# A change to a kernel

A Trainium2 kernel in Tile for eight cores. Each change is traced through the code before it is run; then its result is given, and at the end why.

## The inputs

From the reference program:

~~~python
kernel_name = 'mk_decoder_preln_d1_seqx_r4_27b6a4'
~~~

The reference program's inputs, by name, type and shape, before any split over the cores:

~~~text
x: bfloat16 [64, 128, 256]
ctx_1024: bfloat16 [64, 128, 256]
fside_Bx1xSxS2_0: bfloat16 [64, 1, 128, 128]
L0_attn_Wq: bfloat16 [256, 256]
L0_attn_bq: bfloat16 [256]
L0_attn_Wk: bfloat16 [256, 256]
L0_attn_bk: bfloat16 [256]
L0_attn_Wv: bfloat16 [256, 256]
L0_attn_bv: bfloat16 [256]
L0_attn_Wo: bfloat16 [256, 256]
L0_attn_bo: bfloat16 [256]
L0_xattn_Wq: bfloat16 [1024, 256]
L0_xattn_Wk: bfloat16 [1024, 256]
L0_xattn_Wv: bfloat16 [1024, 256]
L0_xattn_Wo: bfloat16 [256, 1024]
L0_ffn_w1: bfloat16 [1024, 256]
L0_ffn_b1: bfloat16 [1024]
L0_ffn_w2: bfloat16 [256, 1024]
L0_ffn_b2: bfloat16 [256]
~~~

## The kernel

This version passes the check below. Parts that the changes do not touch are left out, as marked.

~~~python
import numpy as np
from concourse import bass, mybir
from concourse.libnrt import PhysicalAddress
from concourse.replica_groups import get_dma_mask_from_physical, logical_to_physical_core_id
dt = mybir.dt
AF = mybir.ActivationFunctionType
ALU = mybir.AluOpType
AX = mybir.AxisListType
BF, F32, F16 = dt.bfloat16, dt.float32, dt.float16
B = 8
MAGIC = 1536.0
CORES = ("core_a", "core_b", "hbm")
def input_shard_spec():
    return {
        "x": (CORES, None, None),
        "ctx_1024": (CORES, None, None),
        "fside_Bx1xSxS2_0": (CORES, None, None, None),
    }
class View:
    def __init__(self, tile, arr, p0, p1, chain):
        self.tile, self.arr, self.p0, self.p1, self.chain = tile, arr, p0, p1, chain
    @property
    def shape(self):
        return (self.p1 - self.p0,) + self.arr.shape[1:]
    def __getitem__(self, idx):
        t = idx if isinstance(idx, tuple) else (idx,)
        a, b, _ = t[0].indices(self.p1 - self.p0)
        return View(self.tile, self.arr[(slice(None),) + t[1:]], self.p0 + a, self.p0 + b, self.chain + [("__getitem__", (idx,), {})])
    def rearrange(self, pattern, **sizes):
        lhs, rhs = [_groups(s) for s in pattern.split("->")]
        known = dict(sizes)
        for g, n in zip(lhs, self.arr.shape):
            rest = 1
            for x in g:
                rest *= known.get(x, 1)
            for x in g:
                if x not in known:
                    known[x] = n // rest
        shape = []
        for g in rhs:
            n = 1
            for x in g:
                n *= known[x]
            shape.append(n)
        return View(self.tile, self.arr.reshape(shape), self.p0, self.p1, self.chain + [("rearrange", (pattern,), sizes)])
    def unsqueeze(self, i):
        return View(self.tile, np.expand_dims(self.arr, i), self.p0, self.p1, self.chain + [("unsqueeze", (i,), {})])
    def to_broadcast(self, shape):
        return View(self.tile, np.broadcast_to(self.arr, (1,) + tuple(shape[1:])), self.p0, self.p1, self.chain + [("to_broadcast", (shape,), {})])
    def real(self):
        r = self.tile.get()
        for m, a, k in self.chain:
            r = getattr(r, m)(*a, **k)
        return r
    def region(self):
        u = np.unique(self.arr)
        return (self.p0, self.p1, int(u[0]), int(u[-1]), u)
# ... lines 58 to 70 left out
def _overlap(a, b):
    if a[0] >= b[1] or b[0] >= a[1] or a[2] > b[3] or b[2] > a[3]:
        return False
    if len(a[4]) == a[3] - a[2] + 1 and len(b[4]) == b[3] - b[2] + 1:
        return True
    return bool(np.intersect1d(a[4], b[4], assume_unique=True).size)
class Lazy:
    def __init__(self, make, shape, dtype, key=None, slots=0, psum=False):
        self.make, self.shape, self.dtype, self.key, self.slots, self.psum = make, list(shape), dtype, key, slots, psum
        self.obj = None
        self.acc = []
        self.left = 0
        self.done = 0
    def get(self):
        if self.obj is None:
            self.obj = self.make()
        return self.obj
    def full(self):
        n = 1
        for x in self.shape[1:]:
            n *= x
        return View(self, np.arange(n).reshape([1] + self.shape[1:]), 0, self.shape[0], [])
    def __getitem__(self, idx):
        return self.full()[idx]
class Pool_:
    def __init__(self, rec, pool, bufs, psum=False, lazy=True):
        self.rec, self.pool, self.bufs, self.psum, self.lazy = rec, pool, bufs, psum, lazy
    def tile(self, shape, dtype, name, tag=None, bufs=None):
        kw = {"name": name}
        if tag:
            kw["tag"] = tag
        if bufs:
            kw["bufs"] = bufs
        make = lambda: self.pool.tile(shape, dtype, **kw)
        if not self.lazy:
            t = Lazy(make, shape, dtype, psum=self.psum)
            t.get()
            return t
        return Lazy(make, shape, dtype, (id(self), tag or name), bufs or self.bufs, self.psum)
def _res(x):
    if isinstance(x, View):
        return x.real()
    if isinstance(x, Lazy):
        return x.get()
    return x
LAT = {"PE": 240.0, "ACT": 190.0, "DVE": 145.0, "POOL": 130.0, "DMA": 0.0}
PATIENCE = 300.0
class Recorder:
    def __init__(self):
        self.on = False
        self.ops = []
        self.prio = 0.0
        self.event = 0
    def engine(self, name, real):
        rec = self
        class E:
            def __getattr__(self, meth):
                def call(*a, **k):
                    if rec.on:
                        return rec.add(name, real, meth, a, k)
                    return getattr(real, meth)(*[_res(x) for x in a], **{q: _res(x) for q, x in k.items()})
                return call
        return E()
    def arrives(self, view, t):
        self.ops.append(dict(eng="DMA", calls=[], reads=[], writes=[view], dur=t, prio=-1e9, ev=-1))
    def add(self, eng, real, meth, a, k):
        writes, reads = [], []
        names = ["out"] if "out" in k else []
# ... lines 139 to 149 left out
        if eng == "PE" and last and last["eng"] == "PE" and last["ev"] == self.event and last["writes"][0].tile is writes[0].tile:
# ... lines 151 to 160 left out
    def either(self, *alts):
        if not self.on:
            return getattr(alts[0][1], alts[0][2])(**{q: _res(x) for q, x in alts[0][3].items()})
        o = None
        for eng, real, meth, k in alts:
            self.add(eng, real, meth, (), k)
            p = self.ops.pop()
            if o is None:
                o = dict(p, eng=None, alts={})
            o["alts"][eng] = (p["dur"], p["calls"])
        self.ops.append(o)
    @staticmethod
    def mode(k):
        l = k.get("lhsT")
        return l is not None and l.shape[0] == 64
    def cost(self, eng, meth, a, k, writes, reads):
# ... lines 177 to 181 left out
        ps = any(r.tile.psum for r in reads)
# ... lines 183 to 193 left out
        if eng == "DVE":
# ... lines 195 to 203 left out
            elif sb and meth in ("tensor_scalar", "tensor_copy"):
                r *= 4 if small else 2
            elif sb and meth == "tensor_tensor" and small:
                r *= 2
            return 65 + n / r + 59 * ptr
        if meth == "tensor_scalar":
            return 175 + (1.47 if ptr > 1 else 1.1) * n
        if k.get("op") == ALU.pow:
            return 330
        return 110 + 2.15 * n
    def schedule(self, free0, win):
        ops = self.ops
        deps = [set() for _ in ops]
        tiles = set()
        for i, o in enumerate(ops):
            seen = {}
            for v, wr in [(v, False) for v in o["reads"]] + [(v, True) for v in o["writes"]]:
                if not isinstance(v, View):
                    continue
                t = v.tile
                reg = v.region()
                for j, jw, jreg in t.acc:
                    if (wr or jw) and j != i and _overlap(reg, jreg):
                        deps[i].add(j)
                seen.setdefault(id(t), (t, []))[1].append((i, wr, reg))
            for t, l in seen.values():
                t.acc += l
                t.left += 1
                tiles.add(t)
        n = len(ops)
        users = [[] for _ in ops]
        cnt = [len(d) for d in deps]
        for i, d in enumerate(deps):
            for j in d:
                users[j].append(i)
        otiles = []
        for o in ops:
            s = {}
            for v in o["reads"] + o["writes"]:
                if isinstance(v, View) and v.tile.key is not None:
                    s[id(v.tile)] = v.tile
            otiles.append(list(s.values()))
# ... lines 246 to 251 left out
        def offer(i):
            for e in ops[i].get("alts") or [ops[i]["eng"]]:
                avail[e].append(i)
# ... lines 255 to 257 left out
        def finish(i, s):
# ... lines 259 to 261 left out
            for u in users[i]:
                same = ops[u]["eng"] == o["eng"]
                lat = LAT[o["eng"]] if not same or o["eng"] in ("DVE", "ACT") else 0.0
                if same and o["eng"] == "PE" and not any(isinstance(v, View) and v.tile.psum and v.tile in [w.tile for w in o["writes"]] for v in ops[u]["reads"]):
                    lat = 0.0
                ready[u] = max(ready[u], e + lat)
                cnt[u] -= 1
                if cnt[u] == 0:
                    offer(u)
            for t in otiles[i]:
                t.left -= 1
                t.done = max(t.done, e + LAT[o["eng"]])
                if t.left == 0:
                    slots[t.key].append(t.done)
# ... lines 276 to 279 left out
        while left:
            best = None
            for e in free:
                cand = []
                for i in avail[e]:
                    s = max(free[e], ready[i])
                    ok = True
                    for t in otiles[i]:
                        if id(t) not in held:
                            fl = slots.setdefault(t.key, [0.0] * t.slots)
                            if not fl:
                                ok = False
                                break
                            s = max(s, min(fl))
                    if ok and "alts" in ops[i]:
                        first = next(iter(ops[i]["alts"]))
                        if e != first and max(free[first], ready[i]) <= s + PATIENCE:
                            continue
                    if ok:
# ... lines 299 to 311 left out
            for t in otiles[i]:
                if id(t) not in held:
                    held.add(id(t))
                    fl = slots[t.key]
                    fl.remove(min(fl))
            free[e] = finish(i, s)
            left -= 1
        order = sorted((i for i in range(n) if ops[i]["calls"]), key=lambda i: (start[i], i))
        self.end = max(free.values())
        return order, start
    def emit(self, order):
        for i in order:
            for real, meth, a, k in self.ops[i]["calls"]:
                getattr(real, meth)(*[_res(x) for x in a], **{q: _res(x) for q, x in k.items()})
def kernel(tc, ins, outs):
    nc = tc.nc
    rec = Recorder()
    V, S, P, T = rec.engine("DVE", nc.vector), rec.engine("ACT", nc.scalar), rec.engine("POOL", nc.gpsimd), rec.engine("PE", nc.tensor)
    SY = rec.engine("SP", nc.sync)
    out = outs[0]
    pools = []
    def pool(name, bufs, space=None):
        cm = tc.tile_pool(name=name, bufs=bufs, **({"space": space} if space else {}))
        p = cm.__enter__()
        pools.append(cm)
        return p
    rconst = pool("const", 1)
    const = Pool_(rec, rconst, 1, lazy=False)
    wk = Pool_(rec, pool("wk", 3), 3)
    st = Pool_(rec, pool("st", 6), 6)
    big = Pool_(rec, pool("big", 2, bass.MemoryType.PSUM), 2, psum=True)
    sm = Pool_(rec, pool("sm", 4, bass.MemoryType.PSUM), 4, psum=True)
    mid_cm = tc.tile_pool(name="mid", bufs=1)
    mid = Pool_(rec, mid_cm.__enter__(), 1, lazy=False)
    def load(name, shape, ap, eng=SY, dtype=BF):
        t = (const if shape[0] == 1 or shape[1] * (shape[2] if len(shape) > 2 else 1) < 64 else mid).tile(shape, dtype, name=name)
        eng.dma_start(out=t[:], in_=ap)
        return t
    x_sb = mid.tile([128, B, 256], BF, name="x_sb")
# ... lines 351 to 355 left out
    def load_t(name, shape, ap, pl=mid):
        t = pl.tile(shape, BF, name=name)
        SY.dma_start_transpose(out=t[:], in_=ap[:, :])
        return t
# ... lines 360 to 365 left out
    W = {}
# ... lines 367 to 373 left out
    W["oT"] = load_t("xWoT", [128, 8, 256], ins["L0_xattn_Wo"])
    w1T = load_t("w1T", [128, 2, 1024], ins["L0_ffn_w1"], const)
    w2T = load_t("w2T", [128, 8, 256], ins["L0_ffn_w2"], const)
    W["w1T"] = w1T
    b1 = load("b1", [128, 8], col("L0_ffn_b1"))
    b2 = load("b2", [1, 256], row("L0_ffn_b2"))
    S.preload_act_table_set("natural_log_exp_and_others")
    def make_ident(name, dtype):
        t = const.tile([128, 128], dtype, name=name)
        P.memset(t[:], 1.0)
        P.affine_select(out=t[:], in_=t[:], pattern=[[-1, 128]], compare_op=ALU.is_equal, fill=0.0, base=0, channel_multiplier=1)
        return t
    ident = make_ident("ident", BF)
    ident16 = make_ident("ident16", F16)
    ident32 = make_ident("ident32", F32)
    cmask = const.tile([128, 128], F32, name="cmask")
    P.memset(cmask[:], 0.0)
    P.affine_select(out=cmask[:], in_=cmask[:], pattern=[[-1, 128]], compare_op=ALU.is_ge, fill=-1e30, base=0, channel_multiplier=1)
    ones1 = const.tile([1, 128], BF, name="ones1")
    V.memset(ones1[:], 1.0)
    ones1f = const.tile([1, 128], F32, name="ones1f")
    V.memset(ones1f[:], 1.0)
    nc3 = const.tile([128, 3], F32, name="nc3")
    V.memset(nc3[:, 0:2], -1.0)
    V.memset(nc3[:, 2:3], -0.25)
    magic = const.tile([128, 1], F32, name="magic")
    V.memset(magic[:], MAGIC)
    mhalf = const.tile([128, 1], F32, name="mhalf")
    V.memset(mhalf[:], -0.5)
    eps = const.tile([128, 1], F32, name="eps")
    V.memset(eps[:], 1e-5)
    def xcopy(dst, src):
        rec.either(("ACT", nc.scalar, "copy", dict(out=dst, in_=src)), ("DVE", nc.vector, "tensor_copy", dict(out=dst, in_=src)))
    def transposes(dst, blocks, idn, dtype, evac):
        n = len(blocks)
        ps = sm.tile([128, 1024], dtype, name="tp", tag="sm")
        for i, blk in enumerate(blocks):
            T.transpose(ps[:, i * 128:(i + 1) * 128], blk, idn[:])
        src = ps[:, 0:n * 128]
        if len(dst.shape) == 3:
            src = src.rearrange("p (n f) -> p n f", n=n)
        xcopy(dst, src)
    def ln_stats(mv, src):
        s6 = st.tile([128, 6], F32, name="s6")
        V.bn_stats(out=s6[:], in_=src)
        V.bn_aggr(out=mv, in_=s6[:])
    def rstd(dst, var):
        S.activation(dst, var, AF.Ln, bias=eps[:, 0:1])
        S.activation(dst, dst, AF.Exp, scale=-0.5)
    def rstd_p(dst, var):
        P.tensor_scalar(out=dst, in0=var, scalar1=1e-5, scalar2=1.0, op0=ALU.add, op1=ALU.mult)
        P.tensor_tensor(out=dst, in0=dst, in1=mhalf[:, 0:1], op=ALU.pow)
    def nbias(dst, mean, rs, eng=P):
        if eng is V:
            V.scalar_tensor_tensor(out=dst, in0=mean, scalar=-1.0, in1=rs, op0=ALU.mult, op1=ALU.mult)
        else:
            P.tensor_scalar(out=dst, in0=mean, scalar1=rs, scalar2=-1.0, op0=ALU.mult, op1=ALU.mult)
    def ln_apply(dst, src, rs, nbv, eng=P):
        k = dict(out=dst, in0=src, scalar1=rs, scalar2=nbv, op0=ALU.mult, op1=ALU.add)
        if eng is None:
            rec.either(("POOL", nc.gpsimd, "tensor_scalar", k), ("DVE", nc.vector, "tensor_scalar", k))
        else:
            eng.tensor_scalar(**k)
    mv1 = const.tile([128, B, 2], F32, name="mv1")
    rs1 = const.tile([128, B], F32, name="rs1")
    nb1 = const.tile([128, B], F32, name="nb1")
    xn = mid.tile([128, B, 256], BF, name="xn")
    xnT = mid.tile([128, 2, B * 128], BF, name="xnT")
    def ln1(lo, hi):
        hs = slice(lo, hi)
        for b in range(lo, hi):
            ln_stats(mv1[:, b, :], x_sb[:, b, :])
        rstd(rs1[:, hs], mv1[:, hs, 1])
        nbias(nb1[:, hs], mv1[:, hs, 0], rs1[:, hs], V)
        for b in range(lo, hi):
            ln_apply(xn[:, b, :], x_sb[:, b, :], rs1[:, b:b + 1], nb1[:, b:b + 1], V if b < 2 else None)
    def ln1_t(lo, hi):
        n = hi - lo
        ps = sm.tile([128, 2, n * 128], BF, name="tp", tag="sm")
        for k in range(2):
            for i in range(n):
                T.transpose(ps[:, k, i * 128:(i + 1) * 128], xn[:, lo + i, k * 128:(k + 1) * 128], ident[:])
        xcopy(xnT[:, :, lo * 128:hi * 128], ps[:])
    G = mid.tile([128, 2, 256], BF, name="G")
    Wvo = mid.tile([128, 2, 256], BF, name="Wvo")
    u_sb = const.tile([128, 2], F32, name="u_sb")
    v_sb = const.tile([128, 2], BF, name="v_sb")
    c_sb = const.tile([1, 1], BF, name="c_sb")
    bvo = const.tile([1, 256], BF, name="bvo")
    bvo_b = mid.tile([128, 256], F32, name="bvo_b")
    b2_b = const.tile([128, 256], F32, name="b2_b")
    xb = mid.tile([128, B, 256], F32, name="xb")
    def fold(dst, lt, rt):
        ps = sm.tile([128, 512], F32, name="gp", tag="sm")
        for m in range(2):
            for j in range(2):
                T.matmul(ps[:, m * 256:(m + 1) * 256], lhsT=lt[:, j, m * 128:(m + 1) * 128], rhs=rt[:, j, :], start=(j == 0), stop=(j == 1))
        xcopy(dst[:].rearrange("p a b -> p (a b)"), ps[:])
    def fold_qk():
        fold(G, WqT, WkT)
        ps = sm.tile([128, 512], F32, name="up", tag="sm")
# ... lines 475 to 482 left out
        S.copy(out=u_sb[:], in_=ps[:, 0:2])
        S.copy(out=v_sb[:], in_=ps[:, 2:4])
        S.copy(out=c_sb[:], in_=ps[0:1, 4:5])
    def fold_vo():
        fold(Wvo, WvT, Wo)
        ps = sm.tile([128, 512], F32, name="up", tag="sm")
        for j in range(2):
            T.matmul(ps[0:1, 256:512], lhsT=bv[:, j:j + 1], rhs=Wo[:, j, :], start=(j == 0), stop=(j == 1))
        V.tensor_tensor(out=bvo[:], in0=ps[0:1, 256:512], in1=bo[:], op=ALU.add)
        bps = sm.tile([128, 512], F32, name="bvo_ps", tag="sm")
        T.matmul(bps[:, 0:256], lhsT=ones1[:], rhs=bvo[:], start=True, stop=True)
        S.copy(out=bvo_b[:], in_=bps[:, 0:256])
    def mk_b2():
        bps = sm.tile([128, 512], F32, name="b2_ps", tag="sm")
        T.matmul(bps[:, 0:256], lhsT=ones1[:], rhs=b2[:], start=True, stop=True)
        xcopy(b2_b[:], bps[:, 0:256])
    def mk_xb(b):
        P.tensor_tensor(out=xb[:, b, :], in0=x_sb[:, b, :], in1=bvo_b[:], op=ALU.add)
    rr = const.tile([128, B], F32, name="rr")
    TT = mid.tile([128, 2, B * 128], BF, name="TT")
    Vp = mid.tile([128, B, 256], BF, name="Vp")
    def proj(lo, hi):
        n = (hi - lo) * 128
        for m in range(2):
            ps = sm.tile([128, 512], F32, name="Tp", tag="sm")
            for j in range(2):
                T.matmul(ps[:, 0:n], lhsT=G[:, j, m * 128:(m + 1) * 128], rhs=xnT[:, j, lo * 128:hi * 128], start=(j == 0), stop=(j == 1))
            rec.either(("ACT", nc.scalar, "activation", dict(out=TT[:, m, lo * 128:hi * 128], in_=ps[:, 0:n], func=AF.Identity, bias=u_sb[:, m:m + 1])),
                       ("DVE", nc.vector, "tensor_scalar", dict(out=TT[:, m, lo * 128:hi * 128], in0=ps[:, 0:n], scalar1=u_sb[:, m:m + 1], scalar2=None, op0=ALU.add)))
        rrp = sm.tile([128, 512], F32, name="rrp", tag="sm")
        for i in range(hi - lo):
            b = lo + i
            for j in range(2):
                T.matmul(rrp[:, i:i + 1], lhsT=xnT[:, j, b * 128:(b + 1) * 128], rhs=v_sb[:, j:j + 1], start=(j == 0), stop=False)
            T.matmul(rrp[:, i:i + 1], lhsT=ones1[:], rhs=c_sb[:], start=False, stop=True)
        S.activation(rr[:, lo:hi], rrp[:, 0:hi - lo], AF.Copy, scale=1.0 / 16.0)
    def projv(b2):
        ps = sm.tile([128, 512], F32, name="Vpp", tag="sm")
        for bb in range(2):
            b = b2 * 2 + bb
            for j in range(2):
                T.matmul(ps[:, bb * 256:(bb + 1) * 256], lhsT=xnT[:, j, b * 128:(b + 1) * 128], rhs=Wvo[:, j, :], start=(j == 0), stop=(j == 1))
        xcopy(Vp[:, b2 * 2:b2 * 2 + 2, :].rearrange("p a b -> p (a b)"), ps[:])
    Vx = mid.tile([128, B, 16, 65], BF, name="Vx")
    P.memset(Vx[:, :, :, 64:65], 1.0)
    kTs, qTs, x2Ts = {}, {}, {}
    def kpart(b, h):
        if h == 0:
            kTs[b] = wk.tile([128, 8, 128], BF, name="kT", bufs=6)
        ps = sm.tile([128, 512], F32, name="kp", tag="sm")
        for e in range(4):
            ee = 4 * h + e
            for j in range(2):
                T.matmul(ps[:, e * 128:(e + 1) * 128], lhsT=W["kT"][:, j, ee * 128:(ee + 1) * 128], rhs=ctxT[:, j, b * 128:(b + 1) * 128], start=(j == 0), stop=(j == 1))
        xcopy(kTs[b][:, 4 * h:4 * h + 4, :].rearrange("p a b -> p (a b)"), ps[:])
    def vpart(b, h):
        ps = sm.tile([128, 512], F32, name="vp", tag="sm")
        for j in range(2):
            T.matmul(ps[:], lhsT=ctxT[:, j, b * 128:(b + 1) * 128], rhs=W["vT"][:, j, h * 512:(h + 1) * 512], start=(j == 0), stop=(j == 1))
        xcopy(Vx[:, b, 8 * h:8 * h + 8, 0:64], ps[:].rearrange("p (h d) -> p h d", h=8))
    def qpart(b, h):
        if h == 0:
            qTs[b] = wk.tile([128, 8, 128], BF, name="qT")
        ps = sm.tile([128, 512], F32, name="qp", tag="sm")
        for e in range(4):
            ee = 4 * h + e
            for j in range(2):
                T.matmul(ps[:, e * 128:(e + 1) * 128], lhsT=W["qT"][:, j, ee * 128:(ee + 1) * 128], rhs=x2Ts[b][:, j, :], start=(j == 0), stop=(j == 1))
        xcopy(qTs[b][:, 4 * h:4 * h + 4, :].rearrange("p a b -> p (a b)"), ps[:])
    x1 = mid.tile([128, B, 256], F32, name="x1")
    x2 = const.tile([128, B, 256], F32, name="x2")
    xn3T = const.tile([128, 2, B * 128], F16, name="xn3T")
    amax = const.tile([128, B], F32, name="amax")
    def self_steps(b):
        bs = slice(b * 128, (b + 1) * 128)
        ps = sm.tile([128, 512], F32, name="rawp", tag="sm")
        for j in range(2):
            T.matmul(ps[:, 0:128], lhsT=TT[:, j, bs], rhs=xnT[:, j, bs], start=(j == 0), stop=(j == 1))
        raw = wk.tile([128, 128], F32, name="raw")
        rec.either(("ACT", nc.scalar, "activation", dict(out=raw[:], in_=ps[:, 0:128], func=AF.Identity, bias=rr[:, b:b + 1], scale=1.0 / 16.0)),
                   ("DVE", nc.vector, "tensor_scalar", dict(out=raw[:], in0=ps[:, 0:128], scalar1=1.0 / 16.0, scalar2=rr[:, b:b + 1], op0=ALU.mult, op1=ALU.add)))
        yield
        nm = st.tile([128, 3], F32, name="nm")
        wsc = wk.tile([128, 128], F32, name="wsc")
        V.tensor_tensor_reduce(out=wsc[:], in0=raw[:], in1=cmask[:], op0=ALU.add, op1=ALU.max, scale=1.0, scalar=-1e30, accum_out=nm[:, 0:1])
        c64 = wk.tile([128, 64], F32, name="c64")
        crs = wk.tile([128, 32], F32, name="crs")
        r4 = raw[:].rearrange("p (a c) -> p a c", c=4)
        c2 = c64[:].rearrange("p (a c) -> p a c", c=2)
        P.tensor_tensor(out=c2, in0=r4[:, :, 0:2], in1=r4[:, :, 2:4], op=ALU.add)
        P.tensor_tensor(out=crs[:], in0=c2[:, :, 0], in1=c2[:, :, 1], op=ALU.add)
        yield
        m8 = wk.tile([128, 64], F32, name="m8")
        work = wk.tile([128, 128], F32, name="work")
        cur = raw
        for it in range(8):
            V.max(out=m8[:, it * 8:(it + 1) * 8], in_=cur[:])
            if it < 7:
                V.match_replace(out=work[:], in_to_replace=m8[:, it * 8:(it + 1) * 8], in_values=cur[:], imm_value=-1e30)
                cur = work
            yield
        V.tensor_reduce(out=nm[:, 2:3], in_=crs[:], axis=AX.X, op=ALU.max)
        P.tensor_scalar(out=nm[:, 1:2], in0=m8[:, 0:1], scalar1=0.0, scalar2=1.0, op0=ALU.max, op1=ALU.mult)
        sp = wk.tile([128, 128], F32, name="sp")
        V.scalar_tensor_tensor(out=sp[:], in0=raw[:], scalar=m8[:, 63:64], in1=raw[:], op0=ALU.is_ge, op1=ALU.mult)
        nb = st.tile([128, 3], F32, name="nb")
        P.tensor_tensor(out=nb[:], in0=nm[:], in1=nc3[:], op=ALU.mult)
        yield
        z = st.tile([128, 3], F32, name="z")
        pw = wk.tile([128, 128], BF, name="pw")
        psx = wk.tile([128, 128], BF, name="psx")
        pc = wk.tile([128, 32], BF, name="pc")
        S.activation(pw[:], wsc[:], AF.Exp, bias=nb[:, 0:1], accum_out=z[:, 0:1])
        S.activation(psx[:], sp[:], AF.Exp, bias=nb[:, 1:2], accum_out=z[:, 1:2])
        S.activation(pc[:], crs[:], AF.Exp, bias=nb[:, 2:3], scale=0.25, accum_out=z[:, 2:3])
        yield
        rz = st.tile([128, 3], F32, name="rz")
        V.reciprocal(out=rz[:], in_=z[:])
        A = wk.tile([128, 128], BF, name="A")
        A1 = wk.tile([128, 128], F32, name="A1")
        A2 = wk.tile([128, 128], F32, name="A2")
        A3 = wk.tile([128, 128], F32, name="A3")
        P.tensor_scalar(out=A1[:], in0=pw[:], scalar1=rz[:, 0:1], scalar2=1.0 / 3.0, op0=ALU.mult, op1=ALU.mult)
        P.tensor_scalar(out=A2[:], in0=psx[:], scalar1=rz[:, 1:2], scalar2=1.0 / 3.0, op0=ALU.mult, op1=ALU.mult)
        P.tensor_scalar(out=A3[:].rearrange("p (a c) -> p a c", c=4), in0=pc[:].unsqueeze(2).to_broadcast([128, 32, 4]), scalar1=rz[:, 2:3], scalar2=1.0 / 12.0,
                        op0=ALU.mult, op1=ALU.mult)
        P.tensor_tensor(out=A1[:], in0=A1[:], in1=A2[:], op=ALU.add)
        P.tensor_tensor(out=A[:], in0=A1[:], in1=A3[:], op=ALU.add)
        yield
        AT = wk.tile([128, 128], BF, name="AT")
        transposes(AT[:], [A[:]], ident, BF, S)
        yield
        po = sm.tile([128, 512], F32, name="avp", tag="sm")
        T.matmul(po[:, 0:256], lhsT=AT[:], rhs=Vp[:, b, :], start=True, stop=True)
        V.tensor_tensor(out=x1[:, b, :], in0=po[:, 0:256], in1=xb[:, b, :], op=ALU.add)
        yield
        mv = st.tile([128, 2], F32, name="l2mv")
        ln_stats(mv[:], x1[:, b, :])
        yield
        rs = st.tile([128, 1], F32, name="l2rs")
        rstd_p(rs[:], mv[:, 1:2])
        yield
        nbv = st.tile([128, 1], F32, name="l2nb")
        nbias(nbv[:], mv[:, 0:1], rs[:])
        xo = wk.tile([128, 256], BF, name="l2xo")
        ln_apply(xo[:], x1[:, b, :], rs[:, 0:1], nbv[:, 0:1], None)
        yield
        x2Ts[b] = wk.tile([128, 2, 128], BF, name="x2T")
        transposes(x2Ts[b][:], [xo[:, k * 128:(k + 1) * 128] for k in range(2)], ident, BF, S)
    NSELF = 20
    Sp, NM, PX, PT, CN = {}, {}, {}, {}, {}
    def s_part(y):
        b, g = y // 2, y % 2
        sp_ = Sp[y] = big.tile([128, 2, 4, 128], F32, name="sps", tag="big")
        for par in range(2):
            T.matmul(sp_[:, par], lhsT=ident[:], rhs=mask_sb[:, b, :].unsqueeze(1).to_broadcast([128, 4, 128]), start=True, stop=False, skip_group_check=True)
        for j in range(4):
            for par in range(2):
                pr = slice(par * 64, par * 64 + 64)
                T.matmul(sp_[:, par, j, :], lhsT=qTs[b][pr, 4 * g + j, :], rhs=kTs[b][pr, 4 * g + j, :], start=False, stop=False, skip_group_check=True)
        NM[y] = st.tile([128, 8], BF, name="negm")
        V.tensor_reduce(out=NM[y][:], in_=sp_[:].rearrange("p a j k -> p (a j) k"), axis=AX.X, op=ALU.max, negate=True)
    def e_part(y):
        sp_ = Sp.pop(y)
        for par in range(2):
            T.matmul(sp_[:, par], lhsT=ident[:], rhs=NM[y][:, 4 * par:4 * par + 4].unsqueeze(2).to_broadcast([128, 4, 128]), start=False, stop=True, skip_group_check=True)
        PX[y] = wk.tile([128, 2, 4, 128], BF, name="px", bufs=2)
        S.activation(PX[y][:], sp_[:], AF.Exp)
    def t_part(y):
        PT[y] = wk.tile([128, 2, 4, 128], BF, name="pt")
        px = PX.pop(y)
        transposes(PT[y][:].rearrange("p a j k -> p (a j) k"), [px[:, i // 4, i % 4, :] for i in range(8)], ident, BF, S)
    def pv(y):
        b, g = y // 2, y % 2
        if g == 0:
            CN[b] = wk.tile([128, 16, 64], BF, name="cn")
        for q in range(2):
            op = sm.tile([128, 512], F32, name="ops", tag="sm")
            for i in range(4):
                hh = 4 * q + i
                par, j = hh % 2, hh // 2
                T.matmul(op[:, i * 65:i * 65 + 65], lhsT=PT[y][:, par, j, :], rhs=Vx[:, b, 8 * g + hh, :], start=True, stop=True)
            ov = op[:, 0:260].rearrange("p (h d) -> p h d", d=65)
            rz = st.tile([128, 4], F32, name="rzx")
            V.reciprocal(out=rz[:], in_=ov[:, :, 64])
            V.tensor_tensor(out=CN[b][:, 8 * g + 4 * q:8 * g + 4 * q + 4, :], in0=ov[:, :, 0:64],
                            in1=rz[:].unsqueeze(2).to_broadcast([128, 4, 64]), op=ALU.mult)
    WP = {}
    def out_half(b, g):
        cT = wk.tile([128, 4, 128], BF, name="cTh")
        cnf = CN[b][:].rearrange("p h d -> p (h d)")
        transposes(cT[:], [cnf[:, (4 * g + e) * 128:(4 * g + e + 1) * 128] for e in range(4)], ident, BF, S)
        if g == 0:
            WP[b] = sm.tile([128, 512], F32, name="wop", tag="sm")
        for e in range(4):
            T.matmul(WP[b][:, 0:256], lhsT=cT[:, e, :], rhs=W["oT"][:, 4 * g + e, :], start=(g == 0 and e == 0), stop=(g == 1 and e == 3))
        if g == 1:
            V.tensor_tensor(out=x2[:, b, :], in0=WP[b][:, 0:256], in1=x1[:, b, :], op=ALU.add)
    def out_steps(b):
        bs = slice(b * 128, (b + 1) * 128)
        if b < B - 1:
            cT = wk.tile([128, 8, 128], BF, name="cT")
            cnf = CN[b][:].rearrange("p h d -> p (h d)")
            transposes(cT[:], [cnf[:, e * 128:(e + 1) * 128] for e in range(8)], ident, BF, S)
        yield
        if b < B - 1:
            po = sm.tile([128, 512], F32, name="wop", tag="sm")
            for e in range(8):
                T.matmul(po[:, 0:256], lhsT=cT[:, e, :], rhs=W["oT"][:, e, :], start=(e == 0), stop=(e == 7))
            V.tensor_tensor(out=x2[:, b, :], in0=po[:, 0:256], in1=x1[:, b, :], op=ALU.add)
        yield
        mv = st.tile([128, 2], F32, name="l3mv")
        ln_stats(mv[:], x2[:, b, :])
        rs = st.tile([128, 1], F32, name="l3rs")
        (rstd if b >= B - 2 else rstd_p)(rs[:], mv[:, 1:2])
        yield
        nbv = st.tile([128, 1], F32, name="l3nb")
        nbias(nbv[:], mv[:, 0:1], rs[:], V if b >= B - 2 else P)
        xo = wk.tile([128, 256], F16, name="l3xo")
        ln_apply(xo[:], x2[:, b, :], rs[:, 0:1], nbv[:, 0:1], V if b >= B - 2 else None)
        yield
        V.tensor_reduce(out=amax[:, b:b + 1], in_=xo[:], axis=AX.X, op=ALU.max, apply_absolute_value=True)
        transposes(xn3T[:, :, bs], [xo[:, k * 128:(k + 1) * 128] for k in range(2)], ident16, F16, S)
    def part_max(dst, src):
        ps = sm.tile([128, 512], F32, name="pmx", tag="sm")
        T.transpose(ps[0:1, 0:128], src, ident32[:])
        t1 = st.tile([1, 1], F32, name="t1")
        V.tensor_reduce(out=t1[:], in_=ps[0:1, 0:128], axis=AX.X, op=ALU.max)
        return t1
    def bcast(dst, src, op=None, const_=0.0, mul=1.0):
        ps = sm.tile([128, 512], F32, name="bcp", tag="sm")
        T.matmul(ps[:, 0:1], lhsT=ones1f[:], rhs=src, start=True, stop=True)
        V.tensor_scalar(out=dst, in0=ps[:, 0:1], scalar1=const_, scalar2=mul, op0=ALU.max, op1=ALU.mult)
    wsc_ = const.tile([128, 2], F32, name="wsc_")
    winv = const.tile([128, 2], F32, name="winv")
    wm = const.tile([128, 2], F32, name="wm")
    wmx = const.tile([128, 2, 4], F32, name="wmx")
    def wmax(i):
        f = (w1T, w2T)[i][:].rearrange("p a b -> p (a b)")
        for c in range(4):
            V.tensor_reduce(out=wmx[:, i, c:c + 1], in_=f[:, c * 512:(c + 1) * 512], axis=AX.X, op=ALU.max, apply_absolute_value=True)
    def quant_w():
        V.tensor_reduce(out=wm[:], in_=wmx[:], axis=AX.X, op=ALU.max)
        for i in range(2):
            t1 = part_max(None, wm[:, i:i + 1])
            bcast(wsc_[:, i:i + 1], t1[:], const_=1e-6, mul=1.0 / 127.0)
        V.reciprocal(out=winv[:], in_=wsc_[:])
        for i, w in enumerate((w1T, w2T)):
            tq = wk.tile([128, 2048], F16, name="tq", bufs=2)
            for c in range(4):
                f = lambda t: t[:].rearrange("p a b -> p (a b)")[:, c * 512:(c + 1) * 512]
                P.tensor_scalar(out=tq[:, c * 512:(c + 1) * 512], in0=f(w), scalar1=winv[:, i:i + 1], scalar2=MAGIC, op0=ALU.mult, op1=ALU.add)
                P.tensor_scalar(out=f(w), in0=tq[:, c * 512:(c + 1) * 512], scalar1=-MAGIC, scalar2=1.0, op0=ALU.add, op1=ALU.mult)
    gx_mine, gh_mine = (const.tile([1, 16], F32, name=n) for n in ("gx_mine", "gh_mine"))
    gx_all, gh_all = (const.tile([1, 8, 16], F32, name=n) for n in ("gx_all", "gh_all"))
    ev = []
    def at(t, fn, *a):
        ev.append((t, len(ev), fn, a))
    at(-30, ln1, 0, 1)
    at(-29, fold_qk)
    at(-28, ln1_t, 0, 1)
    at(-27, proj, 0, 1)
    at(-7.45, ln1, 1, 2)
    at(-7.44, ln1_t, 1, 2)
    at(-7.43, proj, 1, 2)
    at(-6.9, wmax, 0)
    at(-6.9, wmax, 1)
    at(-6.2, fold_vo)
    for b in range(B):
        at(-6.1 + b * 0.8, mk_xb, b)
    at(-6.0, projv, 0)
    at(-5.9, ln1, 2, 4)
    at(-5.8, ln1_t, 2, 4)
    at(-5.7, proj, 2, 4)
    at(-3.5, projv, 1)
    at(-4.0, ln1, 4, 8)
    at(-3.0, ln1_t, 4, 8)
    at(-2.6, proj, 4, 8)
    at(-2.0, projv, 2)
    at(-1.5, projv, 3)
    at(9.5, quant_w)
    at(9.6, mk_b2)
    def clear_exchange():
        for t, n in ((gx_all, 128), (gh_all, 128), (gx_mine, 16), (gh_mine, 16)):
            v = t[:] if n == 16 else t[:].rearrange("p a b -> p (a b)")
            P.tensor_scalar(out=v, in0=amax[0:1, 4:5].to_broadcast([1, n]), scalar1=0.0, scalar2=0.0, op0=ALU.max, op1=ALU.min)
    at(13.5, clear_exchange)
    for g in range(2):
        at(2 * (B - 1) + g + 1.5, out_half, B - 1, g)
    for b in range(B):
        g = self_steps(b)
        s0 = 2 * b - 8.4 if b else -7.5
        for i in range(NSELF):
            at(s0 + i * (0.32 if b else 0.25), next, g, None)
        for h in range(2):
            at(2 * b - 4 + h * 0.5, kpart, b, h)
            at(2 * b - 3 + h * 0.5, vpart, b, h)
            at(2 * b - 1.6 + h * 0.1, qpart, b, h)
        g = out_steps(b)
        for i, t in enumerate((3.5, 4.1, 4.5, 4.9, 5.3)):
            at(2 * b + t, next, g, None)
    for y in range(2 * B):
        at(y - 1, s_part, y)
        at(y - 0.2, e_part, y)
        at(y + 0.6, t_part, y)
        at(y + 1.4, pv, y)
    for view, t in ((x_sb[:, 0:2, :], 3400.0), (x_sb[:, 2:4, :], 3800.0), (x_sb[:, 4:8, :], 4600.0), (WqT[:], 5200.0), (WkT[:], 5800.0), (bq[:], 6000.0), (bk[:], 6100.0),
                    (WvT[:], 6700.0), (Wo[:], 7000.0), (ctxT[:], 9300.0), (W["kT"][:], 11600.0), (bv[:], 11800.0), (bo[:], 11900.0), (W["vT"][:], 14100.0), (W["qT"][:], 16400.0),
                    (mask_sb[:], 17900.0), (W["oT"][:], 20200.0), (w1T[:], 22500.0), (w2T[:], 24800.0), (b1[:], 25000.0), (b2[:], 25100.0)):
        rec.arrives(view, t)
    rec.on = True
    for t, _, fn, a in sorted(ev, key=lambda e: e[:2]):
        rec.prio, rec.event = t, rec.event + 1
        fn(*a)
    rec.on = False
    order, when = rec.schedule({"PE": 3000.0, "ACT": 2000.0, "DVE": 1000.0, "POOL": 5500.0}, {"PE": 100.0})
    print("SCHED", rec.end)
    E_ = mybir.EngineType
    with tc.manual_schedule(engines={E_.PE, E_.Activation, E_.DVE, E_.Pool}):
        rec.emit(order)
    mid_cm.__exit__(None, None, None)
    ffn_cm = tc.tile_pool(name="ffn", bufs=1, reuse_waits="tile")
    ffn = ffn_cm.__enter__()
    GR = [list(range(8))]
    def gmax(local, name):
        ps = sm.tile([128, 512], F32, name="pmx", tag="sm")
        T.transpose(ps[0:1, 0:128], local, ident32[:])
        mine, every = {"gx": (gx_mine, gx_all), "gh": (gh_mine, gh_all)}[name]
        mine, every = mine.get(), every.get()
        V.tensor_reduce(out=mine[:, 0:1], in_=ps[0:1, 0:128], axis=AX.X, op=ALU.max)
        with tc.collective(replica_groups=GR, shared_outs=[every[:]], sems=1) as cc:
            (recv,) = cc.sems
            inc = cc.remote_dma_broadcast_einops(every[:], mine[:], remote_sem=recv, repeat="R p f -> S p R f")
            cc.wait_inc(recv, inc, acquire=[every[:]])
        t2 = const.tile([1, 1], F32, name=name + "t2")
        V.tensor_reduce(out=t2[:], in_=every[:, :, 0], axis=AX.X, op=ALU.max)
        s = const.tile([128, 1], F32, name=name + "s")
        bcast(s[:], t2[:], const_=1e-6, mul=1.0 / 127.0)
        inv = const.tile([128, 1], F32, name=name + "inv")
        V.reciprocal(out=inv[:], in_=s[:])
        return s, inv
    am = const.tile([128, 1], F32, name="am")
    V.tensor_reduce(out=am[:], in_=amax[:], axis=AX.X, op=ALU.max)
    sx, sxi = gmax(am[:, 0:1], "gx")
    sc1 = const.tile([128, 1], F32, name="sc1")
    V.tensor_tensor(out=sc1[:], in0=sx[:], in1=wsc_[:, 0:1], op=ALU.mult)
    b1s = const.tile([128, 8], F32, name="b1s")
    V.tensor_scalar(out=b1s[:], in0=b1[:], scalar1=sc1[:, 0:1], scalar2=None, op0=ALU.mult)
    xq = ffn.tile([128, 2, B * 128], BF, name="xq")
    for n in range(2):
        tq = ffn.tile([128, 2, 512], F16, name="tqx", bufs=2)
        V.tensor_scalar(out=tq[:], in0=xn3T[:, :, n * 512:(n + 1) * 512], scalar1=sxi[:, 0:1], scalar2=MAGIC, op0=ALU.mult, op1=ALU.add)
        V.tensor_scalar(out=xq[:, :, n * 512:(n + 1) * 512], in0=tq[:], scalar1=MAGIC, scalar2=None, op0=ALU.subtract)
    hT = ffn.tile([128, 8, B * 128], F16, name="hT")
    hmax = const.tile([128, 8], F32, name="hmax")
    for e in range(8):
        ps = big.tile([128, 1024], F32, name="hp", tag="big")
        for n in range(2):
            for j in range(2):
                T.matmul(ps[:, n * 512:(n + 1) * 512], lhsT=W["w1T"][:, j, e * 128:(e + 1) * 128], rhs=xq[:, j, n * 512:(n + 1) * 512], start=(j == 0), stop=(j == 1))
        S.activation(hT[:, e, :], ps[:], AF.Gelu, bias=b1s[:, e:e + 1], scale=sc1[:, 0:1])
        V.tensor_reduce(out=hmax[:, e:e + 1], in_=hT[:, e, :], axis=AX.X, op=ALU.max, apply_absolute_value=True)
    hm = const.tile([128, 1], F32, name="hm")
    V.tensor_reduce(out=hm[:], in_=hmax[:], axis=AX.X, op=ALU.max)
    sh, shi = gmax(hm[:, 0:1], "gh")
    sc2 = const.tile([128, 1], F32, name="sc2")
    V.tensor_tensor(out=sc2[:], in0=sh[:], in1=wsc_[:, 1:2], op=ALU.mult)
    yo = ffn.tile([128, B, 256], BF, name="yo")
    P.tensor_scalar(out=b2_b[:], in0=b2_b[:], scalar1=sc2[:, 0:1], scalar2=1.0, op0=ALU.mult, op1=ALU.mult)
    for b in range(B):
        P.tensor_tensor(out=x2[:, b, :], in0=x2[:, b, :], in1=b2_b[:], op=ALU.add)
    gat = ffn.tile([128, 8, B, 256], BF, name="gat")
    for b in range(B):
        cs = slice(b * 128, (b + 1) * 128)
        tq = ffn.tile([128, 8, 128], F16, name="tq2", bufs=3)
        hq = ffn.tile([128, 8, 128], BF, name="hq", bufs=3)
        if b < 2:
            V.tensor_scalar(out=tq[:], in0=hT[:, :, cs], scalar1=shi[:, 0:1], scalar2=MAGIC, op0=ALU.mult, op1=ALU.add)
        else:
            S.activation(tq[:], hT[:, :, cs], AF.Identity, scale=shi[:, 0:1], bias=magic[:, 0:1])
        V.tensor_scalar(out=hq[:], in0=tq[:], scalar1=MAGIC, scalar2=None, op0=ALU.subtract)
        po = sm.tile([128, 512], F32, name="yp", tag="sm")
        for e in range(8):
            T.matmul(po[:, 0:256], lhsT=hq[:, e, :], rhs=w2T[:, e, :], start=(e == 0), stop=(e == 7))
        V.scalar_tensor_tensor(out=yo[:, b, :], in0=po[:, 0:256], scalar=sc2[:, 0:1], in1=x2[:, b, :], op0=ALU.mult, op1=ALU.add)
    NCH = 4
    with tc.collective(replica_groups=GR, shared_outs=[gat[:]], sems=NCH) as cc:
        for arm in tc.SwitchCoreId([mybir.EngineType.Pool, mybir.EngineType.SP], n=128):
            rank = arm.logical % 8
            tgt_phys = logical_to_physical_core_id(arm.logical - rank, arm.node_id_4)
            pa = PhysicalAddress.from_phys(tgt_phys, node_id=arm.node_id_4)
            mask = get_dma_mask_from_physical(arm.pa.phys, tgt_phys)
            if rank == 0:
                cc.wait_entry_barrier(synchronizes=[gat[:]])
                tot = sum(bin(get_dma_mask_from_physical(logical_to_physical_core_id(arm.logical + r, arm.node_id_4), tgt_phys)).count("1") for r in range(1, 8))
                with tc.manual_schedule(engines={mybir.EngineType.SP}):
                    for c in range(NCH):
                        lo, hi = c * (B // NCH), (c + 1) * (B // NCH)
                        SY.dma_start(out=out[lo:hi].rearrange("b q d -> q b d"), in_=yo[:, lo:hi])
                        cc.wait_inc(cc.sems[c], tot, acquire=[gat[:, 1:8, lo:hi, :]])
                        for r in range(1, 8):
                            SY.dma_start(out=out[B * r + lo:B * r + hi].rearrange("b q d -> q b d"), in_=gat[:, r, lo:hi])
            else:
                for c in range(NCH):
                    bsl = slice(c * (B // NCH), (c + 1) * (B // NCH))
                    cc.remote_dma(gat[:, rank, bsl, :], yo[:, bsl, :], remote_sem=cc.sems[c], pid=pa.pnc, routing_id=pa.rid, dma_engine_mask=mask)
    ffn_cm.__exit__(None, None, None)
    for cm in reversed(pools):
        cm.__exit__(None, None, None)
~~~

## The check

Each version is built for the chip and then run in the instruction-level simulator with its race detector on. The run must end, and the outputs must be finite and agree with the reference within bounds. A version can fail by a data race, a semaphore race, a deadlock, NaN or inf, wrong values, a read of memory that it has not written, or a refusal by the build. The simulator fills memory that was never written with NaN and refuses most reads of bytes that still belong to an earlier tile. Tile gives a tile its slot at its first write; tiles of one tag take their slots in the order in which the code first writes them, while other ready work may be reordered; a deadlock over slots is found when the kernel is built.

## Change 1, to the kernel above

~~~diff
--- before.py
+++ after.py
@@ -766,7 +766,7 @@
         for t, n in ((gx_all, 128), (gh_all, 128), (gx_mine, 16), (gh_mine, 16)):
             v = t[:] if n == 16 else t[:].rearrange("p a b -> p (a b)")
             P.tensor_scalar(out=v, in0=amax[0:1, 4:5].to_broadcast([1, n]), scalar1=0.0, scalar2=0.0, op0=ALU.max, op1=ALU.min)
-    at(13.5, clear_exchange)
+    at(16.0, clear_exchange)
     for g in range(2):
         at(2 * (B - 1) + g + 1.5, out_half, B - 1, g)
     for b in range(B):
@@ -779,8 +779,9 @@
             at(2 * b - 3 + h * 0.5, vpart, b, h)
             at(2 * b - 1.6 + h * 0.1, qpart, b, h)
         g = out_steps(b)
+        late = 2.5 if 3 <= b < B - 1 else 0.0
         for i, t in enumerate((3.5, 4.1, 4.5, 4.9, 5.3)):
-            at(2 * b + t, next, g, None)
+            at(2 * b + t + late, next, g, None)
     for y in range(2 * B):
         at(y - 1, s_part, y)
         at(y - 0.2, e_part, y)
@@ -804,7 +805,11 @@
     ffn_cm = tc.tile_pool(name="ffn", bufs=1, reuse_waits="tile")
     ffn = ffn_cm.__enter__()
     GR = [list(range(8))]
-    def gmax(local, name):
+    def keep_warm(n):
+        ps = sm.tile([128, 512], F32, name="idle", tag="sm")
+        for _ in range(n):
+            T.matmul(ps[:], lhsT=ident[:], rhs=W["w1T"][:, 0, 0:512], start=True, stop=True)
+    def gmax(local, name, warm):
         ps = sm.tile([128, 512], F32, name="pmx", tag="sm")
         T.transpose(ps[0:1, 0:128], local, ident32[:])
         mine, every = {"gx": (gx_mine, gx_all), "gh": (gh_mine, gh_all)}[name]
@@ -814,57 +819,65 @@
             (recv,) = cc.sems
             inc = cc.remote_dma_broadcast_einops(every[:], mine[:], remote_sem=recv, repeat="R p f -> S p R f")
             cc.wait_inc(recv, inc, acquire=[every[:]])
+        keep_warm(warm[0])
         t2 = const.tile([1, 1], F32, name=name + "t2")
         V.tensor_reduce(out=t2[:], in_=every[:, :, 0], axis=AX.X, op=ALU.max)
         s = const.tile([128, 1], F32, name=name + "s")
         bcast(s[:], t2[:], const_=1e-6, mul=1.0 / 127.0)
+        keep_warm(warm[1])
         inv = const.tile([128, 1], F32, name=name + "inv")
         V.reciprocal(out=inv[:], in_=s[:])
         return s, inv
-    am = const.tile([128, 1], F32, name="am")
-    V.tensor_reduce(out=am[:], in_=amax[:], axis=AX.X, op=ALU.max)
-    sx, sxi = gmax(am[:, 0:1], "gx")
-    sc1 = const.tile([128, 1], F32, name="sc1")
-    V.tensor_tensor(out=sc1[:], in0=sx[:], in1=wsc_[:, 0:1], op=ALU.mult)
-    b1s = const.tile([128, 8], F32, name="b1s")
-    V.tensor_scalar(out=b1s[:], in0=b1[:], scalar1=sc1[:, 0:1], scalar2=None, op0=ALU.mult)
-    xq = ffn.tile([128, 2, B * 128], BF, name="xq")
-    for n in range(2):
-        tq = ffn.tile([128, 2, 512], F16, name="tqx", bufs=2)
-        V.tensor_scalar(out=tq[:], in0=xn3T[:, :, n * 512:(n + 1) * 512], scalar1=sxi[:, 0:1], scalar2=MAGIC, op0=ALU.mult, op1=ALU.add)
-        V.tensor_scalar(out=xq[:, :, n * 512:(n + 1) * 512], in0=tq[:], scalar1=MAGIC, scalar2=None, op0=ALU.subtract)
-    hT = ffn.tile([128, 8, B * 128], F16, name="hT")
-    hmax = const.tile([128, 8], F32, name="hmax")
-    for e in range(8):
-        ps = big.tile([128, 1024], F32, name="hp", tag="big")
+    with tc.manual_schedule(engines={E_.PE}):
+        am = const.tile([128, 1], F32, name="am")
+        V.tensor_reduce(out=am[:], in_=amax[:], axis=AX.X, op=ALU.max)
+        sx, sxi = gmax(am[:, 0:1], "gx", (5, 5))
+        sc1 = const.tile([128, 1], F32, name="sc1")
+        V.tensor_tensor(out=sc1[:], in0=sx[:], in1=wsc_[:, 0:1], op=ALU.mult)
+        b1s = const.tile([128, 8], F32, name="b1s")
+        V.tensor_scalar(out=b1s[:], in0=b1[:], scalar1=sc1[:, 0:1], scalar2=None, op0=ALU.mult)
+        xq = ffn.tile([128, 2, B * 128], BF, name="xq")
         for n in range(2):
-            for j in range(2):
-                T.matmul(ps[:, n * 512:(n + 1) * 512], lhsT=W["w1T"][:, j, e * 128:(e + 1) * 128], rhs=xq[:, j, n * 512:(n + 1) * 512], start=(j == 0), stop=(j == 1))
-        S.activation(hT[:, e, :], ps[:], AF.Gelu, bias=b1s[:, e:e + 1], scale=sc1[:, 0:1])
-        V.tensor_reduce(out=hmax[:, e:e + 1], in_=hT[:, e, :], axis=AX.X, op=ALU.max, apply_absolute_value=True)
-    hm = const.tile([128, 1], F32, name="hm")
-    V.tensor_reduce(out=hm[:], in_=hmax[:], axis=AX.X, op=ALU.max)
-    sh, shi = gmax(hm[:, 0:1], "gh")
-    sc2 = const.tile([128, 1], F32, name="sc2")
-    V.tensor_tensor(out=sc2[:], in0=sh[:], in1=wsc_[:, 1:2], op=ALU.mult)
-    yo = ffn.tile([128, B, 256], BF, name="yo")
-    P.tensor_scalar(out=b2_b[:], in0=b2_b[:], scalar1=sc2[:, 0:1], scalar2=1.0, op0=ALU.mult, op1=ALU.mult)
-    for b in range(B):
-        P.tensor_tensor(out=x2[:, b, :], in0=x2[:, b, :], in1=b2_b[:], op=ALU.add)
-    gat = ffn.tile([128, 8, B, 256], BF, name="gat")
-    for b in range(B):
-        cs = slice(b * 128, (b + 1) * 128)
-        tq = ffn.tile([128, 8, 128], F16, name="tq2", bufs=3)
-        hq = ffn.tile([128, 8, 128], BF, name="hq", bufs=3)
-        if b < 2:
-            V.tensor_scalar(out=tq[:], in0=hT[:, :, cs], scalar1=shi[:, 0:1], scalar2=MAGIC, op0=ALU.mult, op1=ALU.add)
-        else:
-            S.activation(tq[:], hT[:, :, cs], AF.Identity, scale=shi[:, 0:1], bias=magic[:, 0:1])
-        V.tensor_scalar(out=hq[:], in0=tq[:], scalar1=MAGIC, scalar2=None, op0=ALU.subtract)
-        po = sm.tile([128, 512], F32, name="yp", tag="sm")
+            tq = ffn.tile([128, 2, 512], F16, name="tqx", bufs=2)
+            V.tensor_scalar(out=tq[:], in0=xn3T[:, :, n * 512:(n + 1) * 512], scalar1=sxi[:, 0:1], scalar2=MAGIC, op0=ALU.mult, op1=ALU.add)
+            V.tensor_scalar(out=xq[:, :, n * 512:(n + 1) * 512], in0=tq[:], scalar1=MAGIC, scalar2=None, op0=ALU.subtract)
+        hT = ffn.tile([128, 8, B * 128], F16, name="hT")
+        hmax = const.tile([128, 9], F32, name="hmax")
         for e in range(8):
-            T.matmul(po[:, 0:256], lhsT=hq[:, e, :], rhs=w2T[:, e, :], start=(e == 0), stop=(e == 7))
-        V.scalar_tensor_tensor(out=yo[:, b, :], in0=po[:, 0:256], scalar=sc2[:, 0:1], in1=x2[:, b, :], op0=ALU.mult, op1=ALU.add)
+            ps = big.tile([128, 1024], F32, name="hp", tag="big")
+            for n in range(2):
+                for j in range(2):
+                    T.matmul(ps[:, n * 512:(n + 1) * 512], lhsT=W["w1T"][:, j, e * 128:(e + 1) * 128], rhs=xq[:, j, n * 512:(n + 1) * 512], start=(j == 0), stop=(j == 1))
+            parts = [slice(0, 1024)] if e < 7 else [slice(0, 512), slice(512, 1024)]
+            for i, q in enumerate(parts):
+                S.activation(hT[:, e, q], ps[:, q], AF.Gelu, bias=b1s[:, e:e + 1], scale=sc1[:, 0:1])
+                V.tensor_reduce(out=hmax[:, e + i:e + i + 1], in_=hT[:, e, q], axis=AX.X, op=ALU.max, apply_absolute_value=True)
+        keep_warm(9)
+        hm = const.tile([128, 1], F32, name="hm")
+        V.tensor_reduce(out=hm[:], in_=hmax[:], axis=AX.X, op=ALU.max)
+        sh, shi = gmax(hm[:, 0:1], "gh", (5, 5))
+        sc2 = const.tile([128, 1], F32, name="sc2")
+        V.tensor_tensor(out=sc2[:], in0=sh[:], in1=wsc_[:, 1:2], op=ALU.mult)
+        yo = ffn.tile([128, B, 256], BF, name="yo")
+        P.tensor_scalar(out=b2_b[:], in0=b2_b[:], scalar1=sc2[:, 0:1], scalar2=1.0, op0=ALU.mult, op1=ALU.mult)
+        for b in range(4, B):
+            P.tensor_tensor(out=x2[:, b, :], in0=x2[:, b, :], in1=b2_b[:], op=ALU.add)
+        gat = ffn.tile([128, 8, B, 256], BF, name="gat")
+        for b in range(B):
+            cs = slice(b * 128, (b + 1) * 128)
+            tq = ffn.tile([128, 8, 128], F16, name="tq2", bufs=3)
+            hq = ffn.tile([128, 8, 128], BF, name="hq", bufs=3)
+            if b < 2:
+                V.tensor_scalar(out=tq[:], in0=hT[:, :, cs], scalar1=shi[:, 0:1], scalar2=MAGIC, op0=ALU.mult, op1=ALU.add)
+            else:
+                S.activation(tq[:], hT[:, :, cs], AF.Identity, scale=shi[:, 0:1], bias=magic[:, 0:1])
+            V.tensor_scalar(out=hq[:], in0=tq[:], scalar1=MAGIC, scalar2=None, op0=ALU.subtract)
+            po = sm.tile([128, 512], F32, name="yp", tag="sm")
+            for e in range(8):
+                T.matmul(po[:, 0:256], lhsT=hq[:, e, :], rhs=w2T[:, e, :], start=(e == 0), stop=(e == 7 and b >= 4))
+            if b < 4:
+                T.matmul(po[:, 0:256], lhsT=ones1[:], rhs=b2[:], start=False, stop=True)
+            V.scalar_tensor_tensor(out=yo[:, b, :], in0=po[:, 0:256], scalar=sc2[:, 0:1], in1=x2[:, b, :], op0=ALU.mult, op1=ALU.add)
     NCH = 4
     with tc.collective(replica_groups=GR, shared_outs=[gat[:]], sems=NCH) as cc:
         for arm in tc.SwitchCoreId([mybir.EngineType.Pool, mybir.EngineType.SP], n=128):
~~~

### Trace

1. The diff in order.
   - `clear_exchange` moves from 13.5 to 16.0. It reads `amax[0:1, 4:5]` and writes `gx_all`, `gh_all`, `gx_mine`, `gh_mine`.
   - `late = 2.5` delays the five `out_steps` events for b = 3..6. These touch tags `cn`, `cT`, `l3*`, `sm`, and the tiles `x2`, `amax`, `xn3T`.
   - `keep_warm(n)` adds a [128, 512] F32 tile of tag `sm` and n matmuls. `gmax` gains `warm`.
   - The FFN body goes inside `tc.manual_schedule(engines={E_.PE})`.
   - `hmax` grows from 8 to 9 columns, and e = 7 is split into two halves.
   - The `x2 += b2_b` loop shrinks to b = 4..7. For b < 4 a matmul of `ones1` and `b2` closes the `yp` group.

2. Does `clear_exchange` still find `amax[:, 4:5]` written? The writer is step five of `out_steps(4)`, now at 8 + 5.3 + 2.5 = 15.8, and the read is at 16.0. Events run in `sorted(ev, key=lambda e: e[:2])`, so the write is recorded first and `_overlap` gives the read an edge on it. Left at 13.5, the read would have been recorded before its writer; the moved time and the delay belong together.

3. Does the later clear overtake the exchange? All four clears are in `ops`, emitted by `rec.emit(order)` before `gmax` is reached. On each core the local `tensor_reduce` into `mine[:, 0:1]` follows in program order and Tile tracks that write-after-write. `tc.collective(... shared_outs=[every[:]])` is still entered after the clear in the code. The collective's calls are unchanged. Its internal barrier is not printed, but the local order it receives (clear, then collective) is the old one.

4. Generator steps: `out_steps` has four yields, and five `next` calls run it to its end. With the delay they fall at these times:
   - b = 3: 12.0, 12.6, 13.0, 13.4, 13.8.
   - b = 6: 18.0 to 19.8.
   - b = 7 undelayed: 17.5 to 19.3.

   `CN[3]` is completed by `pv(7)` at 8.4, before 12.0. `CN[6]` is completed by `pv(13)` at 14.4, before 18.0. For b = 7, `out_half` at 16.5 writes `x2[:, 7]` and the statistics read it at 18.5. No read is recorded ahead of its writer.

5. Tag `cn` has three slots. `CN[6]` is first written by `pv(12)` at 13.4 and needs the slot of `CN[3]`, whose transposes are at 12.0. `CN[7]` starts at 15.4 and needs that of `CN[4]`, read at 14.0. `CN[5]`, `CN[6]` and `CN[7]` then share the three slots with no successor. The margin falls from 3.9 to 1.4 but the order stays positive.

6. Could four `ops` PSUM tiles hold all `sm` slots while DVE waits for a `cn` slot, with the freeing transpose short of `sm`? That would need both `ops` tiles of `pv(12)` and both of `pv(13)` (13.4 and 14.4) issued before the `cT` transposes of b = 3 (12.0). Those transposes depend only on `CN[3]`, finished around 8.4, so they become ready several events earlier and carry the smaller priority. The choice rule among candidates is in the left-out lines of `schedule`; the printed lines give no cycle, only a smaller margin.

7. `keep_warm` operands. `ident` is [128, 128] BF and `W["w1T"][:, 0, 0:512]` is [128, 512] BF. Both are `const` tiles, so `mid_cm.__exit__` does not release them: `load_t("w1T", ..., const)`. The output is 512 × 4 = 2048 bytes, one whole bank, as the PSUM rule in the Trainium skill requires. Every matmul has `start=True`, so nothing stale is added. No one reads the tile, so its contents do not matter. `w1T` was overwritten with integers by `quant_w` during emission, earlier in the code.

8. Can PE program order deadlock over `sm`? The order on PE is: `pmx` transpose, five idle matmuls, `bcp`, five idle, `hp` 0..7, nine idle, `pmx`, five idle, `bcp`, five idle, then `yp` 0..7. `pmx` is freed by the DVE reduce into `mine`, needing nothing later on PE. `bcp` needs `t2`, which needs the exchange, which needs `mine`, whose transpose is already earlier on PE. Idle tiles have no readers and are freed by PE itself. With four slots there is no backward wait. Peers behave alike: each sends before its own `bcp` can block.

9. `hp` uses tag `big`, two slots. For e = 2 the PE waits for the activation of e = 0, which depends on `sc1` and `b1s`, both following the first `bcp`. `xq` also precedes. At e = 7, `q` is 0:512 then 512:1024, one bank each, and both are inside the written [128, 1024] tile. `hT[:, 7, q]` is read by the matching reduce.

10. `hmax` columns: e = 0..6 write columns 0..6; e = 7 writes 7 and 8 through `e + i`. The final reduce reads nine columns, all written; no NaN enters `hm`. The two half maxima equal the old row maximum.

11. Bias path, b = 0: the group starts at e = 0, `stop` is False at e = 7, and `ones1` [1, 128] times `b2` [1, 256] adds with `start=False` into the same 256 columns. The Trainium skill's accumulation rule makes this an add, since the first matmul cleared the bits and set them on those columns. The result is (`hq`·`w2` + `b2`)·`sc2` + `x2`, against the old `hq`·`w2`·`sc2` + (`x2` + `b2`·`sc2`): equal but for rounding. `b2` has shape[0] == 1, so `load` placed it in `const`; `ones1` is there too and set to 1.0.

12. b = 4..7: `stop` is True at e = 7 and `x2` gets the scaled `b2_b`. The bias is added once for each b: 0..3 by matmul, 4..7 by Pool. Pool touches only SBUF tiles here. `yo` reads `x2[:, b, :]` after the Pool add through tracked dependences.

13. The new manual block wraps `tc.collective` for `gx` and `gh` but names only PE, and closes before the `gat` collective. The printed calls put no visible PE work inside the collective. Whether the builder accepts this nesting is not shown; the verdict does not assume a refusal.

14. Weighing: no race, unwritten read or value change follows from the printed lines. The riskiest new access is the `cn` and `sm` reuse under the delay, closed by consumption at 2b + 6.0 before reuse at 2b + 7.4; the early `amax` read is closed by 15.8 < 16.0. The forecast is a pass, with remaining doubt on the left-out scheduler lines and the nesting.

Verdict before the run: it passes the check (chance of passing: 82 in 100).

### Result

The version passed the check.

## Why change 1 passed

A near version read memory that it had not written, or went out of bounds:

~~~text
concourse.bass_interp.WorkerFailure: Worker process crashed during simulation: 1 (exit code 1), 2 (exit code 1), 3 (exit code 1), 4 (exit code 1), 5 (exit code 1), 6 (exit code 1), 7 (exit code 1), 8 (exit code 1)
Worker 1 raised RuntimeError: Attempt to read data for sbuf tensor amax_202 (id: 56) accessed memory that's uninitialized
(The other workers' errors are in this exception's `raised`, and on stderr.)
~~~

From that version to this one:

~~~diff
--- before.py
+++ after.py
@@ -767,5 +767,5 @@
             v = t[:] if n == 16 else t[:].rearrange("p a b -> p (a b)")
             P.tensor_scalar(out=v, in0=amax[0:1, 4:5].to_broadcast([1, n]), scalar1=0.0, scalar2=0.0, op0=ALU.max, op1=ALU.min)
-    at(13.5, clear_exchange)
+    at(16.0, clear_exchange)
     for g in range(2):
         at(2 * (B - 1) + g + 1.5, out_half, B - 1, g)
~~~

The place where it could most easily break is the operand of the clears: `in0=amax[0:1, 4:5]`. Column 4 of `amax` is written once, by the `tensor_reduce` in the last step of `out_steps(4)`. With `late = 2.5` that step is at 8 + 5.3 + 2.5 = 15.8, where before the change it was at 13.3. `at(16.0, clear_exchange)` keeps the read behind it.

The deciding rule comes from the code. Events are recorded in `sorted(ev, key=lambda e: e[:2])`, and `schedule` draws an edge only to accesses already in `t.acc`. A read recorded first therefore gets no edge on its writer; the later write gets one on the read instead. `emit` then issues the read first.

The near version differs only in `at(13.5, clear_exchange)`, 2.3 before 15.8, and its message is a read of uninitialized `amax_202`. The message names the tensor, not the instruction; the reader is the clear, since the only other printed read of `amax`, the reduce into `am`, comes after the whole emission and so after every column is written. In the passing kernel 13.3 < 13.5 protected the same line.

The rest holds: `b2` enters each `yp` group once for b < 4 and through Pool for the others, and all nine `hmax` columns are written.

The trace in hindsight. The forecast was right. Step 2 decided it: writer at 15.8, reader at 16.0, and the reversed order at 13.5, which the near version's message confirms. Step 14 ranked the `cn` and `sm` reuse above the `amax` read; the near run shows the `amax` order failing, while no run shows the reuse failing. Step 6 rested on the left-out choice rule of `schedule`, step 3 on the collective's unprinted entry behaviour, and step 13 left the nesting of `tc.collective` in `tc.manual_schedule` open. The pass settles all three for this build and simulator only; the chip is not run.

To carry over. When a change delays events in a recorder that draws dependences in event order, recompute the time of every write against each read of the same tile, including reads used only as a dummy operand such as `amax[0:1, 4:5]`.
